# Pacing of the routed-row scatters on the gpsimd queue, and the order of the vector engine's per-batch routing and second-norm stages

A Trainium2 kernel in raw Bass, reviewed for correctness before it was run.

## The reference

~~~python
import numpy as np
import jax
import jax.numpy as jnp
def _softmax(x, axis=-1):
    return jax.nn.softmax(x, axis=axis)
def _gelu(x):
    return jax.nn.gelu(x, approximate=True)
def _silu(x):
    return jax.nn.silu(x)
def _sigmoid(x):
    return jax.nn.sigmoid(x)
def _layernorm(x, axis=-1, eps=1e-05):
    m = jnp.mean(x, axis=axis, keepdims=True)
    v = jnp.var(x, axis=axis, keepdims=True)
    return (x - m) / jnp.sqrt(v + eps)
def _scatter_add(tgt, idx, src, axis=0):
    return tgt.at[idx].add(src)
def _segment_sum(src, seg, n):
    return jax.ops.segment_sum(src, seg, n)
kernel_name = 'mk_vit_tower_d1_tok_img768_r4_592249'
def setup_inputs(seed: int=0):
    np.random.seed(seed)
    _w = jnp.asarray
    def _rec_inputs():
        import jax
        import jax.numpy as jnp
        _rk = jax.random.key(seed)
        x = -0.000596345 + 1.00056 * jax.random.normal(jax.random.fold_in(_rk, 1), (8, 3, 64, 64), jnp.float32)
        return x
    x = _rec_inputs()
    def _L0_tok_setup():
        import jax, jax.numpy as jnp
        import numpy as np
        B = 16
        IMG = 64
        CH = 3
        EMBED = 64
        GP = 16
        PRE = [1, 2, 4]
        N_LEVELS = 3
        FUSED = EMBED * N_LEVELS
        def hilbert_flat_indices(n):
            t = np.arange(n * n, dtype=np.int64)
            x = np.zeros(n * n, dtype=np.int64)
            y = np.zeros(n * n, dtype=np.int64)
            s = 1
            while s < n:
                rx = 1 & t // 2
                ry = 1 & (t ^ rx)
                swap = ry == 0
                flip = swap & (rx == 1)
                x = np.where(flip, s - 1 - x, x)
                y = np.where(flip, s - 1 - y, y)
                x2 = np.where(swap, y, x)
                y2 = np.where(swap, x, y)
                x, y = (x2, y2)
                x = x + s * rx
                y = y + s * ry
                t = t // 4
                s *= 2
            return y * n + x
        def _level(x, idx, W, b, p, gp):
            Bsz, C, H, _ = x.shape
            h = H // p
            t = x.reshape(Bsz, C, h, p, h, p).transpose(0, 2, 4, 3, 5, 1).reshape(Bsz, h * h, p * p * C)
            t = t[:, idx]
            t = t.reshape(Bsz, h * h // gp, gp * p * p * C)
            return t @ W.T + b
        def _interp_linear(x, n_out):
            L = x.shape[1]
            pos = (jnp.arange(n_out, dtype=jnp.float32) + 0.5) * (L / n_out) - 0.5
            pos = jnp.clip(pos, 0.0, L - 1)
            i0 = jnp.floor(pos).astype(jnp.int32)
            i1 = jnp.minimum(i0 + 1, L - 1)
            w = (pos - i0).astype(x.dtype)
            return x[:, i0] * (1.0 - w)[None, :, None] + x[:, i1] * w[None, :, None]
        key = jax.random.key(seed)
        ks = jax.random.split(key, 9)
        inp = {'x': jax.random.normal(ks[0], (B, CH, IMG, IMG), jnp.float32)}
        for i, p in enumerate(PRE):
            din = CH * p * p * GP
            inp[f'W{i}'] = jax.random.normal(ks[1 + 2 * i], (EMBED, din), jnp.float32) * din ** (-0.5)
            inp[f'b{i}'] = jax.random.normal(ks[2 + 2 * i], (EMBED,), jnp.float32) * 0.02
        inp['Wf'] = jax.random.normal(ks[7], (FUSED, FUSED), jnp.float32) * FUSED ** (-0.5)
        inp['bf'] = jax.random.normal(ks[8], (FUSED,), jnp.float32) * 0.02
        for i, p in enumerate(PRE):
            inp[f'idx{i}'] = jnp.asarray(hilbert_flat_indices(IMG // p), jnp.int32)
        return inp
    _L0_tok_all = _L0_tok_setup()
    _L0_tok_in = {k: v for k, v in _L0_tok_all.items() if k in ('W0', 'b0', 'W1', 'b1', 'W2', 'b2', 'Wf', 'bf', 'idx0', 'idx1', 'idx2')}
    del _L0_tok_all
    def _L0_attn_setup():
        import jax, jax.numpy as jnp
        import numpy as np
        EPS = 1e-06
        H = 12
        def _phi(x):
            return jax.nn.elu(x) + 1.0
        key = jax.random.key(seed)
        k1, k2, k3 = jax.random.split(key, 3)
        B, N, D = (32, 256, 192)
        x = jax.random.normal(k1, (B, N, D), dtype=jnp.float32)
        W_qkv = jax.random.normal(k2, (D, 3 * D), dtype=jnp.float32) * D ** (-0.5)
        W_out = jax.random.normal(k3, (D, D), dtype=jnp.float32) * D ** (-0.5)
        b_out = jnp.zeros((D,), dtype=jnp.float32)
        return {'x': x, 'W_qkv': W_qkv, 'W_out': W_out, 'b_out': b_out}
    _L0_attn_all = _L0_attn_setup()
    _L0_attn_in = {k: v for k, v in _L0_attn_all.items() if k in ('W_qkv', 'W_out', 'b_out')}
    del _L0_attn_all
    def _L0_ffn_setup():
        import jax, jax.numpy as jnp
        import numpy as np
        E = 16
        K = 4
        H = 192
        I = 384
        LIMIT = 7.0
        ALPHA = 1.702
        EPS = 1e-05
        def rmsnorm(x, scale):
            xf = x.astype(jnp.float32)
            inv = jax.lax.rsqrt(jnp.mean(xf * xf, axis=-1, keepdims=True) + EPS)
            return (xf * inv).astype(x.dtype) * scale
        def swiglu(x, limit=LIMIT, alpha=ALPHA):
            x_glu = x[..., ::2]
            x_lin = x[..., 1::2]
            x_glu = jnp.minimum(x_glu, limit)
            x_lin = jnp.clip(x_lin, -limit, limit)
            return x_glu * jax.nn.sigmoid(alpha * x_glu) * (x_lin + 1.0)
        key = jax.random.key(seed)
        ks = jax.random.split(key, 7)
        s = 0.02
        return {'x': jax.random.normal(ks[0], (2, 256, H), dtype=jnp.float32), 'norm_scale': jnp.ones((H,), dtype=jnp.float32), 'gate_w': jax.random.normal(ks[1], (E, H), dtype=jnp.float32) * s, 'gate_b': jnp.zeros((E,), dtype=jnp.float32), 'mlp1_w': jax.random.normal(ks[2], (E, 2 * I, H), dtype=jnp.float32) * s, 'mlp1_b': jax.random.normal(ks[3], (E, 2 * I), dtype=jnp.float32) * s, 'mlp2_w': jax.random.normal(ks[4], (E, H, I), dtype=jnp.float32) * s, 'mlp2_b': jax.random.normal(ks[5], (E, H), dtype=jnp.float32) * s}
    _L0_ffn_all = _L0_ffn_setup()
    _L0_ffn_in = {k: v for k, v in _L0_ffn_all.items() if k in ('norm_scale', 'gate_w', 'gate_b', 'mlp1_w', 'mlp1_b', 'mlp2_w', 'mlp2_b')}
    del _L0_ffn_all
    return {'x': x, 'L0_tok_W0': _L0_tok_in['W0'], 'L0_tok_b0': _L0_tok_in['b0'], 'L0_tok_W1': _L0_tok_in['W1'], 'L0_tok_b1': _L0_tok_in['b1'], 'L0_tok_W2': _L0_tok_in['W2'], 'L0_tok_b2': _L0_tok_in['b2'], 'L0_tok_Wf': _L0_tok_in['Wf'], 'L0_tok_bf': _L0_tok_in['bf'], 'L0_tok_idx0': _L0_tok_in['idx0'], 'L0_tok_idx1': _L0_tok_in['idx1'], 'L0_tok_idx2': _L0_tok_in['idx2'], 'L0_attn_W_qkv': _L0_attn_in['W_qkv'], 'L0_attn_W_out': _L0_attn_in['W_out'], 'L0_attn_b_out': _L0_attn_in['b_out'], 'L0_ffn_norm_scale': _L0_ffn_in['norm_scale'], 'L0_ffn_gate_w': _L0_ffn_in['gate_w'], 'L0_ffn_gate_b': _L0_ffn_in['gate_b'], 'L0_ffn_mlp1_w': _L0_ffn_in['mlp1_w'], 'L0_ffn_mlp1_b': _L0_ffn_in['mlp1_b'], 'L0_ffn_mlp2_w': _L0_ffn_in['mlp2_w'], 'L0_ffn_mlp2_b': _L0_ffn_in['mlp2_b']}
def reference(x, L0_tok_W0, L0_tok_b0, L0_tok_W1, L0_tok_b1, L0_tok_W2, L0_tok_b2, L0_tok_Wf, L0_tok_bf, L0_tok_idx0, L0_tok_idx1, L0_tok_idx2, L0_attn_W_qkv, L0_attn_W_out, L0_attn_b_out, L0_ffn_norm_scale, L0_ffn_gate_w, L0_ffn_gate_b, L0_ffn_mlp1_w, L0_ffn_mlp1_b, L0_ffn_mlp2_w, L0_ffn_mlp2_b):
    import jax
    import jax.numpy as jnp
    def _L0_tok_ref(x, W0, b0, W1, b1, W2, b2, Wf, bf, idx0, idx1, idx2):
        import jax, jax.numpy as jnp
        import numpy as np
        B = 16
        IMG = 64
        CH = 3
        EMBED = 64
        GP = 16
        PRE = [1, 2, 4]
        N_LEVELS = 3
        FUSED = EMBED * N_LEVELS
        def hilbert_flat_indices(n):
            t = np.arange(n * n, dtype=np.int64)
            x = np.zeros(n * n, dtype=np.int64)
            y = np.zeros(n * n, dtype=np.int64)
            s = 1
            while s < n:
                rx = 1 & t // 2
                ry = 1 & (t ^ rx)
                swap = ry == 0
                flip = swap & (rx == 1)
                x = np.where(flip, s - 1 - x, x)
                y = np.where(flip, s - 1 - y, y)
                x2 = np.where(swap, y, x)
                y2 = np.where(swap, x, y)
                x, y = (x2, y2)
                x = x + s * rx
                y = y + s * ry
                t = t // 4
                s *= 2
            return y * n + x
        def _level(x, idx, W, b, p, gp):
            Bsz, C, H, _ = x.shape
            h = H // p
            t = x.reshape(Bsz, C, h, p, h, p).transpose(0, 2, 4, 3, 5, 1).reshape(Bsz, h * h, p * p * C)
            t = t[:, idx]
            t = t.reshape(Bsz, h * h // gp, gp * p * p * C)
            return t @ W.T + b
        def _interp_linear(x, n_out):
            L = x.shape[1]
            pos = (jnp.arange(n_out, dtype=jnp.float32) + 0.5) * (L / n_out) - 0.5
            pos = jnp.clip(pos, 0.0, L - 1)
            i0 = jnp.floor(pos).astype(jnp.int32)
            i1 = jnp.minimum(i0 + 1, L - 1)
            w = (pos - i0).astype(x.dtype)
            return x[:, i0] * (1.0 - w)[None, :, None] + x[:, i1] * w[None, :, None]
        Ws = [(idx0, W0, b0, PRE[0]), (idx1, W1, b1, PRE[1]), (idx2, W2, b2, PRE[2])]
        outs = [_level(x, idx, W, b, p, GP) for idx, W, b, p in Ws]
        n_tokens = outs[0].shape[1]
        outs = [outs[0]] + [_interp_linear(o, n_tokens) for o in outs[1:]]
        y = jnp.concatenate(outs, axis=-1)
        return y @ Wf.T + bf
    def _L0_attn_ref(x, W_qkv, W_out, b_out):
        import jax, jax.numpy as jnp
        import numpy as np
        EPS = 1e-06
        H = 12
        def _phi(x):
            return jax.nn.elu(x) + 1.0
        B, N, D = x.shape
        d = D // H
        x_ = jnp.pad(x, ((0, 0), (0, 1), (0, 0)))
        qkv = x_ @ W_qkv
        q, k, v = jnp.split(qkv, 3, axis=-1)
        q = q.reshape(B, N + 1, H, d)
        k = k.reshape(B, N + 1, H, d)
        v = v.reshape(B, N + 1, H, d)
        q = _phi(q)
        k = _phi(k)
        kv = jnp.einsum('bshd,bshm->bhdm', k, v)
        z = 1.0 / (jnp.einsum('blhd,bhd->blh', q, k.sum(axis=1)) + EPS)
        out = jnp.einsum('blhd,bhdm,blh->blhm', q, kv, z)
        out = out.reshape(B, N + 1, D)
        out = out @ W_out + b_out
        return out[:, :-1, :]
    def _L0_ffn_ref(x, norm_scale, gate_w, gate_b, mlp1_w, mlp1_b, mlp2_w, mlp2_b):
        import jax, jax.numpy as jnp
        import numpy as np
        E = 16
        K = 4
        H = 192
        I = 384
        LIMIT = 7.0
        ALPHA = 1.702
        EPS = 1e-05
        def rmsnorm(x, scale):
            xf = x.astype(jnp.float32)
            inv = jax.lax.rsqrt(jnp.mean(xf * xf, axis=-1, keepdims=True) + EPS)
            return (xf * inv).astype(x.dtype) * scale
        def swiglu(x, limit=LIMIT, alpha=ALPHA):
            x_glu = x[..., ::2]
            x_lin = x[..., 1::2]
            x_glu = jnp.minimum(x_glu, limit)
            x_lin = jnp.clip(x_lin, -limit, limit)
            return x_glu * jax.nn.sigmoid(alpha * x_glu) * (x_lin + 1.0)
        B, T, _ = x.shape
        t = rmsnorm(x, norm_scale)
        g = jnp.einsum('bth,eh->bte', t, gate_w) + gate_b
        top_vals, top_idx = jax.lax.top_k(g, K)
        route_w = jax.nn.softmax(top_vals, axis=-1)
        t_flat = t.reshape(B * T, H)
        idx_flat = top_idx.reshape(B * T, K)
        w_flat = route_w.reshape(B * T, K)
        onehot = jax.nn.one_hot(idx_flat, E, dtype=t_flat.dtype)
        comb = jnp.einsum('nke,nk->ne', onehot, w_flat)
        h = jnp.einsum('nh,ech->nec', t_flat, mlp1_w) + mlp1_b
        a = swiglu(h)
        y = jnp.einsum('nec,ehc->neh', a, mlp2_w) + mlp2_b
        out_flat = jnp.einsum('neh,ne->nh', y, comb)
        return x + out_flat.reshape(B, T, H)
    h = _L0_tok_ref(x, L0_tok_W0, L0_tok_b0, L0_tok_W1, L0_tok_b1, L0_tok_W2, L0_tok_b2, L0_tok_Wf, L0_tok_bf, L0_tok_idx0, L0_tok_idx1, L0_tok_idx2)
    h = h + _L0_attn_ref(_layernorm(h, axis=-1), L0_attn_W_qkv, L0_attn_W_out, L0_attn_b_out)
    h = h + _L0_ffn_ref(_layernorm(h, axis=-1), L0_ffn_norm_scale, L0_ffn_gate_w, L0_ffn_gate_b, L0_ffn_mlp1_w, L0_ffn_mlp1_b, L0_ffn_mlp2_w, L0_ffn_mlp2_b)
    return h
_drawn_inputs = setup_inputs
def setup_inputs(seed=0):
    import zlib
    import numpy as np
    out = dict(_drawn_inputs(seed))
    spreads = {'L0_attn_b_out': (0.0, 0.1), 'L0_ffn_norm_scale': (1.0, 0.6), 'L0_ffn_gate_b': (0.0, 0.8)}
    factors = {'L0_tok_b0': 2.902,
     'L0_tok_b1': 3.075,
     'L0_tok_b2': 2.955,
     'L0_ffn_gate_w': 3.867,
     'L0_ffn_mlp1_w': 3.491,
     'L0_ffn_mlp1_b': 8.0,
     'L0_ffn_mlp2_w': 3.403,
     'L0_ffn_mlp2_b': 8.0}
    for name, (base, spread) in spreads.items():
        noise = np.random.default_rng([zlib.crc32(name.encode()), seed]).standard_normal(out[name].shape)
        drawn = base * np.exp(spread * noise) if base else spread * noise
        out[name] = jnp.asarray(drawn.astype(out[name].dtype))
    for name, factor in factors.items():
        out[name] = (out[name] * factor).astype(out[name].dtype)
    return out
~~~

## The kernel before

This version passed the check below.

Parts that the change does not touch are left out, as marked.

~~~python
import numpy as np
import concourse.bass as bass
from concourse import mybir
from contextlib import ExitStack
F32 = mybir.dt.float32
F16 = mybir.dt.float16
I32 = mybir.dt.int32
U32 = mybir.dt.uint32
ALU = mybir.AluOpType
ACT = mybir.ActivationFunctionType
AX = mybir.AxisListType
P = 128
NB, NTOK, D = 8, 256, 192
NT = NB * NTOK // P
ROWS = NB * NTOK
D1 = D - P
EMB, GP, CH = 64, 16, 3
HD = 16
NH, NH0 = D // HD, P // HD
HW = HD + 1
ND0 = NH0 * HW
NDW = NH * HW
QW = 2 * P
NE, TOPK, HID = 16, 4, 384
QT = ROWS // P
TILES = ROWS * TOPK // P + NE - 1
STEPS = TILES
RING = 8
ROWC = D1 + 5
CAP = ROWS + P
HC = HID // P
ROWW = D + NE + 1
BUFS = 4
S1 = 2.0 ** 9
S2 = 2.0 ** 9
SA = 2.0 ** 9
SQ = 2.0 ** 9
LN_EPS, RMS_EPS, ATT_EPS = 1e-5, 1e-5, 1e-6
LIMIT, ALPHA = 7.0, 1.702
SIGMAX = float(1.0 / (1.0 + np.exp(-np.float64(LIMIT * ALPHA))))
MAGIC = 1597463007.0
def build(nc, x0, x1, x2, idx, w0t, w1t, w2t, wft, bcol, wqk, wo, gw, gb, m1a, m1c, m2, sraw,
          c32, c16, p1, p2, pads, out):
    with ExitStack() as ctx:
        def sb(name, shape, dt=F32):
            return ctx.enter_context(nc.sbuf_tensor(name, shape, dt))
        def sem(name):
            return ctx.enter_context(nc.semaphore(name))
        xs = nc.dram_tensor("xs", [NE * CAP + P, ROWW], F32, kind="Internal").ap()
        acc_odd = nc.dram_tensor("acc_odd", [ROWS + P, D], F32, kind="Internal").ap()
# ... lines 51 to 67 left out
        BC = sb("BC", [P, 2])
        WA = sb("WA", [P, 2 * (QW + 2 * D) + 2 * D])
        WQK = WA[:, 0:2 * (QW + 2 * D)].rearrange("p (k n) -> p k n", k=2)
        WO = WA[:, 2 * (QW + 2 * D):2 * (QW + 2 * D) + 2 * D].rearrange("p (k n) -> p k n", k=2)
        WQK16 = sb("WQK16", [P, 4, QW + 2 * D], F16)
        GW = sb("GW", [P, 2, NE])
        GS = sb("GS", [P, 2, NE])
        GS16 = sb("GS16", [P, 4, NE], F16)
        GB = sb("GB", [P, NE])
        lz = sb("lz", [P, D])
        h_all = sb("h_all", [P, NT, D])
        RW = 11136
        R = sb("R", [P, RW])
# ... lines 81 to 97 left out
        G = 2 * HID
# ... lines 99 to 146 left out
        assert mark[0] <= RW - 2 * ROWS
        rowb = carve([BUFS, 2, ROWW])
        rows = rowb.rearrange("p s t n -> p (s t n)").bitcast(F16).rearrange("p (s t n) -> p s t n", s=BUFS, t=2)
        att, zz = carve([2, D]), carve([2, 2 * NH])
        attT = carve([2, 256])
# ... lines 152 to 158 left out
        Mx, Mall = carve([NT, NE], F16), carve([NB, NE], F16)
        sl_i = carve([BUFS, 8], I32)
        mark[0] = tail
        cnt_i, cnt, tt_e = carve([NE], I32), carve([6, NE]), carve([6])
# ... lines 163 to 172 left out
        pairs = [ctx.enter_context(nc.psum_tensor(f"pair{k}", [P, 2, 512], F32)) for k in range(4)]
# ... lines 174 to 186 left out
        s_by = sem("s_by_batch"); s_x = sem("s_level_matmul"); s_xe = sem("s_level_copied_by_vector"); s_xa = sem("s_level_copied_by_scalar")
        s_ms = sem("s_constants_set")
        s_h = sem("s_h_matmul"); s_he = sem("s_h_copied")
        s_dv = sem("s_vector_chain")
        s_hn = sem("s_hn"); s_hh = sem("s_hn_high"); s_hr = sem("s_hn_rows"); s_hnt = sem("s_hn_transposed"); s_hnte = sem("s_hnT_copied")
        s_kv = sem("s_kv"); s_q = sem("s_q"); s_ke = sem("s_k_parts"); s_qe = sem("s_q_parts")
        s_phk = sem("s_phi_k"); s_phq = sem("s_phi_q")
        s_stt = sem("s_state"); s_kvm = sem("s_state_masked"); s_nd = sem("s_num_den"); s_atr = sem("s_att_rows"); s_att_t = sem("s_att_transposed")
        s_att = sem("s_attT_copied"); s_o = sem("s_attention_out"); s_h2 = sem("s_h2")
        s_tp = sem("s_tp"); s_th = sem("s_high_rows"); s_tpt = sem("s_tp_transposed"); s_tpte = sem("s_tpT_copied")
        s_ga = sem("s_gate"); s_row = sem("s_rows_ready")
        s_z = sem("s_zero_rows"); s_zd = sem("s_zeros_stored")
        s_mv = sem("s_second_statistics"); s_rr = sem("s_second_roots")
        s_gs = sem("s_gate_weights_scaled"); s_gc = sem("s_gates_copied"); s_ah = sem("s_attention_weights_high"); s_al = sem("s_attention_weights_low")
        s_nx = sem("s_top_negated"); s_ex = sem("s_top_exp"); s_cb = sem("s_comb_ready")
        s_mr = sem("s_members"); s_ma = sem("s_members_summed"); s_rp = sem("s_rank"); s_ru = sem("s_rank_used"); s_sl = sem("s_slots")
        s_idr = sem("s_row_numbers"); s_sct = [sem(f"s_rows_scattered{k}") for k in range(BUFS)]
        s_cn = sem("s_counts"); s_pr = sem("s_pad_starts"); s_pad = sem("s_pads_stored")
        s_base = sem("s_base"); s_based = sem("s_base_stored")
        s_tabt = sem("s_table_columns"); s_tabp = sem("s_table_row"); s_tab = sem("s_table_ready")
        s_gr = [sem(f"s_tile_loaded{k}") for k in range(RING)]
        s_tr = sem("s_tile_transposed"); s_tc = sem("s_tile_copied"); s_l1 = sem("s_hidden"); s_sg = sem("s_sigmoid")
        s_lin = sem("s_linear_clipped"); s_u = sem("s_gated"); s_a = sem("s_a"); s_at = sem("s_a_transposed"); s_ahi = sem("s_a_high"); s_alo = sem("s_a_low")
        s_l2 = sem("s_y"); s_y = sem("s_y_weighted"); s_sc = [sem(f"s_scattered{k}") for k in range(2)]
        s_fin = sem("s_final")
        block = ctx.enter_context(nc.Block())
        def wait(eng, s, v):
            if v > 0:
                eng.wait_ge(s, v)
        NCONST = 3 * 16
        def store_pads(eng, experts):
            eng.wait_ge(s_pr, 1)
            for e in experts:
                a = eng.value_load(prow[0:1, e:e + 1], min_val=0, max_val=NE * CAP - P)
                eng.dma_start(xs[bass.ds(a, P), :], pads).then_inc(s_pad, 16)
        @block.sync
        def _(sp):
            sp.dma_start(idx_sb[:, :], idx).then_inc(s_idx, 16)
            sp.dma_start(C32[:, :], c32).then_inc(s_c, 16)
            sp.dma_start(C16[:, :], c16).then_inc(s_c, 16)
            sp.dma_start(srow_raw[:, :], sraw).then_inc(s_c, 16)
            def load_expert(e):
                a, c, d = raw(e)
                sp.dma_start(a, m1a[e, :, :]).then_inc(s_raw[e], 16)
                sp.dma_start(c[0:D1, :], m1c[e, 0:D1, :]).then_inc(s_raw[e], 16)
                sp.dma_start(c[D1:ROWC, :], m1c[e, D1:ROWC, :]).then_inc(s_raw[e], 16)
                sp.dma_start(d, m2[e, :, :]).then_inc(s_raw[e], 16)
            for e in range(NE - 3):
                load_expert(e)
            sp.dma_start(WQK, wqk.rearrange("(k p) n -> p k n", p=P)).then_inc(s_aw, 16)
            sp.dma_start(GW[:, :, :], gw.rearrange("(k p) n -> p k n", p=P)).then_inc(s_aw, 16)
            sp.dma_start(GB[:, :], gb).then_inc(s_aw, 16)
            sp.dma_start(WO[:, 0, :], wo[0:P, :]).then_inc(s_aw, 16)
            sp.dma_start(WO[0:D1 + 1, 1, :], wo[P:D + 1, :]).then_inc(s_aw, 16)
            load_expert(NE - 3)
            load_expert(NE - 2)
            sp.wait_ge(s_by, 2)
            sp.wait_ge(s_x, 6)
            load_expert(NE - 1)
            sp.wait_ge(s_lo, NE)
            sp.dma_start(W1s[D1:P, :, 2, :], W1s[0:D1, :, 2, :]).then_inc(s_dup, 16)
            sp.wait_ge(s_z, 1)
            for t in range(NT + 1):
                sp.dma_start(acc_odd[t * P:(t + 1) * P, :], lz[:, :]).then_inc(s_zd, 16)
            sp.dma_start(out[ROWS:ROWS + P, :], lz[:, :]).then_inc(s_zd, 16)
            sp.dma_start(xs[NE * CAP:NE * CAP + P, :], pads).then_inc(s_pad, 16)
            ov = out[0:ROWS, :].rearrange("(t p) n -> p t n", p=P)
            for b in range(NB):
                sp.wait_ge(s_base, b + 1)
                sp.dma_start(ov[:, 2 * b:2 * b + 2, :], h_all[:, 2 * b:2 * b + 2, :]).then_inc(s_based, 16)
            store_pads(sp, range(0, NE // 2))
            sp.wait_ge(s_tab, 1)
            sp.wait_ge(s_pad, 16 * (NE + 1))
            for k in range(BUFS):
                sp.wait_ge(s_sct[k], 16 * 8 * NB // BUFS)
            for t in range(STEPS):
                off = sp.value_load(tab[0:1, 1, t:t + 1], min_val=0, max_val=NE * CAP)
                if t >= RING:
                    sp.wait_ge(s_sc[t % 2], 16 * ((t - RING) // 2 + 1))
                sp.dma_start(Gr32[:, t % RING, :], xs[bass.ds(off, P), :]).then_inc(s_gr[t % RING], 16)
        @block.gpsimd
        def _(po):
            po.memset(lz[:, :], 0.0).then_inc(s_z, 1)
            po.wait_ge(s_z, 1)
            po.memset(CT1[D1:D1 + 1, :], 1.0).then_inc(s_ms, 1)
            po.wait_ge(s_ms, 1)
            po.wait_ge(s_idx, 16)
            def take(dst, src, col, s):
                po.indirect_dma_start(out=dst, out_offset=None, in_=src,
                                      in_offset=bass.IndirectOffsetOnAxis(ap=idx_sb[:, col:col + 1], axis=0)).then_inc(s, 16)
            for j in range(2):
                take(G2w[:, 384 * j:384 * (j + 1)], x2, 40 + j, s_g2)
            for j in range(8):
                take(G1w[:, 96 * j:96 * (j + 1)], x1, 32 + j, s_g1)
            for k in range(2):
                for j in range(16):
                    q = 16 * k + j
                    take(G0w[:, 24 * q:24 * (q + 1)], x0, q, s_g0[k])
            po.wait_ge(s_h, 1)
            po.wait_ge(s_lo, NE)
            po.memset(vx[:, :, :, :], 1.0).then_inc(s_ms, 1)
            po.wait_ge(s_ms, 2)
            po.wait_ge(s_h, NB)
            po.memset(attT[D1:D1 + 1, 1, :], 1.0).then_inc(s_ms, 1)
            po.wait_ge(s_ms, 3)
            po.memset(Mall[:, 0, :], 0.0).then_inc(s_ma, 1)
            for b in range(NB):
                q = b % BUFS
                po.wait_ge(s_sl, b + 1)
                po.tensor_copy(rowb[:, q, :, D + NE:D + NE + 1].bitcast(I32),
                               idx_sb[:, 42 + 2 * b:42 + 2 * b + 2].rearrange("p (t n) -> p t n", n=1)).then_inc(s_idr, 1)
                po.wait_ge(s_idr, b + 1)
                for j in range(2):
                    for k in range(TOPK):
                        n = TOPK * j + k
                        po.indirect_dma_start(out=xs, out_offset=bass.IndirectOffsetOnAxis(ap=sl_i[:, q, n:n + 1], axis=0),
                                              in_=rowb[:, q, j, :], in_offset=None).then_inc(s_sct[q], 16)
            po.wait_ge(s_tab, 1)
            for k in range(BUFS):
                po.wait_ge(s_sct[k], 16 * 8 * NB // BUFS)
            po.memset(Cb[D1:67, :, :], 1.0).then_inc(s_ms, 1)
            po.wait_ge(s_zd, 16 * (NT + 2))
            po.wait_ge(s_based, 16 * NB)
            for t in range(STEPS):
                po.wait_ge(s_y, t + 1)
                wait(po, s_sc[t % 2], 16 * (t // 2))
                li = Gr32[:, t % RING, D + NE:D + NE + 1].bitcast(I32)
                po.indirect_dma_start(out=(out, acc_odd)[t % 2], out_offset=bass.IndirectOffsetOnAxis(ap=li, axis=0),
                                      in_=yv[:, t % 4, :], in_offset=None, compute_op=ALU.add).then_inc(s_sc[t % 2], 16)
            for k in range(2):
                po.wait_ge(s_sc[k], 16 * ((STEPS + 1 - k) // 2))
            po.dma_start(out[0:ROWS, :], acc_odd[0:ROWS, :], accum_op=ALU.add, max_dma_last_dim=4096).then_inc(s_fin, 16)
            po.wait_ge(s_fin, 16)
        chain = {}
        def link(eng, ins):
            chain["n"] = chain.get("n", 0) + 1
            ins.then_inc(s_dv, 1)
            eng.wait_ge(s_dv, chain["n"])
        @block.vector
        def _(ve):
            ve.wait_ge(s_c, NCONST)
            ve.tensor_scalar(srow[:, :], srow_raw[:, 0:3], S1, None, ALU.mult).then_inc(s_sr, 1)
            ve.wait_ge(s_sr, 1)
            def low(e):
                a, c, d = raw(e)
                ve.wait_ge(s_hi, e + 1)
                ve.scalar_tensor_tensor(out=W1s[:, e, 1, :], in0=a, scalar=srow[:, 0:1],
                                        in1=W1s[:, e, 0, :], op0=ALU.mult, op1=ALU.subtract)
                ve.scalar_tensor_tensor(out=W1s[0:ROWC, e, 3, :], in0=c, scalar=srow[0:ROWC, 1:2],
                                        in1=W1s[0:ROWC, e, 2, :], op0=ALU.mult, op1=ALU.subtract)
                ve.scalar_tensor_tensor(out=W2s[:, e, 1, :], in0=d, scalar=S2,
                                        in1=W2s[:, e, 0, :], op0=ALU.mult, op1=ALU.subtract).then_inc(s_lo, 1)
            def copy_split(dst, k, n, h):
                ve.wait_ge(s_x, n)
                ve.tensor_copy(dst[:, :, 4 * k:4 * k + 4, :],
                               bank[k][0:96, :].rearrange("p (b h g) -> p h b g", b=4, h=h)).then_inc(s_xe, 1)
            def by_batch0(k):
                ve.wait_ge(s_by, 1)
                ve.wait_ge(s_g0[k], 16 * 16)
                ve.tensor_copy(B0r[:, k].rearrange("p b (j c) -> p j b c", j=16), G0[:, k]).then_inc(s_by, 1)
            def copy_x0(k):
                ve.wait_ge(s_x, 15 + 4 * k)
                ve.tensor_copy(X0T[:, 0, :], bank[0][0:48, :]).then_inc(s_xe, 1)
            def copy_level0(k):
                ve.wait_ge(s_x, 16 + 4 * k)
                ve.tensor_scalar(CT0v[0:EMB, 0:4, k, :], l0bank[0][0:EMB, :].rearrange("p (b t) -> p b t", b=4),
                                 BC[0:EMB, 0:1], None, ALU.add).then_inc(s_xe, 1)
            ve.wait_ge(s_g2, 32)
            ve.tensor_copy(B2r.rearrange("p b (j f) -> p j b f", j=2), G2).then_inc(s_by, 1)
            low(0)
            copy_split(XT2, 0, 1, 8)
            copy_split(XT2, 1, 2, 8)
            low(1)
            ve.wait_ge(s_x, 3)
            ve.tensor_copy(o2, bank[2][:, 0:64]).then_inc(s_xe, 1)
            low(2)
            ve.wait_ge(s_g1, 16 * 8)
            ve.tensor_copy(B1r.rearrange("p b (j f) -> p j b f", j=8), G1).then_inc(s_by, 1)
            low(3)
            copy_split(XT1, 0, 4, 2)
            copy_split(XT1, 1, 5, 2)
            low(4)
            ve.wait_ge(s_x, 6)
            ve.tensor_copy(o1, bank[2][:, 0:256].rearrange("p (b e) -> p b e", b=4)).then_inc(s_xe, 1)
            for e in range(5, 10):
                low(e)
            by_batch0(0)
            low(10)
            copy_x0(0)
            low(11)
            copy_level0(0)
            low(12)
            ve.wait_ge(s_aw, 16 * 5)
            ve.tensor_scalar(GS[:, 0, :], GW[:, 0, :], srow_raw[:, 0:1], None, ALU.mult)
            ve.tensor_scalar(GS[:, 1, :], GW[:, 1, :], srow_raw[:, 3:4], None, ALU.mult).then_inc(s_gs, 1)
            ve.wait_ge(s_ah, 1)
            ve.scalar_tensor_tensor(out=WQK16[:, 1, :], in0=WQK[:, 0, :], scalar=SQ, in1=WQK16[:, 0, :],
                                    op0=ALU.mult, op1=ALU.subtract)
            ve.scalar_tensor_tensor(out=WQK16[0:D1, 3, :], in0=WQK[0:D1, 1, :], scalar=SQ, in1=WQK16[0:D1, 2, :],
                                    op0=ALU.mult, op1=ALU.subtract)
            ve.scalar_tensor_tensor(out=GS16[:, 1, :], in0=GS[:, 0, :], scalar=SQ, in1=GS16[:, 0, :],
                                    op0=ALU.mult, op1=ALU.subtract)
            ve.scalar_tensor_tensor(out=GS16[0:D1, 3, :], in0=GS[0:D1, 1, :], scalar=SQ, in1=GS16[0:D1, 2, :],
                                    op0=ALU.mult, op1=ALU.subtract).then_inc(s_al, 1)
            low(13)
            by_batch0(1)
            low(14)
            copy_x0(1)
            copy_level0(1)
            low(15)
            ve.wait_ge(s_lo, NE)
            def rsqrt(y, v, s0):
                link(ve, ve.tensor_scalar(y.bitcast(I32), v.bitcast(I32), -0.5, MAGIC, ALU.mult, ALU.add))
                for _ in range(3):
                    link(ve, ve.scalar_tensor_tensor(out=s0, in0=y, scalar=-0.5, in1=v, op0=ALU.mult, op1=ALU.mult))
                    link(ve, ve.tensor_tensor(s0, s0, y, ALU.mult))
                    link(ve, ve.scalar_tensor_tensor(out=y, in0=s0, scalar=1.5, in1=y, op0=ALU.add, op1=ALU.mult))
            def first_statistics(b0, b1):
                t0, t1 = 2 * b0, 2 * b1
                for t in range(t0, t1):
                    ve.wait_ge(s_he, t // 2 + 1)
                    ins = ve.bn_stats(bst[:, t, :], h_all[:, t, :])
                link(ve, ins)
                for t in range(t0, t1):
                    ins = ve.bn_aggr(mv[:, t, :], bst[:, t, :])
                link(ve, ins)
                link(ve, ve.tensor_scalar(ve1[:, t0:t1], mv[:, t0:t1, 1], LN_EPS, None, ALU.add))
                rsqrt(rs1[:, t0:t1], ve1[:, t0:t1], nw[:, t0:t1])
            def normalise(b):
                p = b % 2
                wait(ve, s_hr, b)
# ... lines 418 to 451 left out
                link(ve, ve.tensor_scalar(z, nd[:, :, HD], ATT_EPS, None, ALU.add))
                link(ve, ve.reciprocal(z, z))
                wait(ve, s_att_t, b)
                ve.tensor_tensor(att.rearrange("p t (h d) -> p (t h) d", d=HD), nd[:, :, 0:HD],
                                 z.rearrange("p (g d) -> p g d", d=1).broadcast_to([P, 2 * NH, HD]),
                                 ALU.mult).then_inc(s_atr, 1)
            def second_statistics(b):
                h2 = h_all[:, 2 * b:2 * b + 2, :]
                ve.wait_ge(s_o, b + 1)
                link(ve, ve.tensor_tensor(h2, h2, bank[6][:, 0:2 * D].rearrange("p (t n) -> p t n", t=2), ALU.add))
                for j in range(2):
                    ins = ve.bn_stats(bst[:, 2 * b + j, :], h_all[:, 2 * b + j, :])
                ins.then_inc(s_h2, 1)
                ve.wait_ge(s_h2, b + 1)
                for j in range(2):
                    ins = ve.bn_aggr(mv2[:, 2 * b + j, :], bst[:, 2 * b + j, :])
                ins.then_inc(s_mv, 1)
            def roots(b):
                p = b % 2
                var, mean = mv2[:, 2 * b:2 * b + 2, 1], mv2[:, 2 * b:2 * b + 2, 0]
                f = "p a t -> p (a t)"
                y, v = rr[:, p, :, :].rearrange(f), vv[:, p, :, :].rearrange(f)
                s0, s1, s2 = nw2[:, p, 0, :], nw2[:, p, 1, :], nw2[:, p, 2, :]
                ve.wait_ge(s_mv, b + 1)
                wait(ve, s_base, b - 1)
                link(ve, ve.tensor_scalar(vv[:, p, 0, :], var, LN_EPS, None, ALU.add))
                link(ve, ve.scalar_tensor_tensor(out=vv[:, p, 1, :], in0=vv[:, p, 0, :], scalar=RMS_EPS, in1=var,
                                                 op0=ALU.mult, op1=ALU.add))
                rsqrt(y, v, s0)
                ve.scalar_tensor_tensor(out=s1[:, 0:2], in0=mean, scalar=-1.0, in1=rr[:, p, 0, :],
                                        op0=ALU.mult, op1=ALU.mult)
                ve.tensor_scalar(s2[:, 0:2], rr[:, p, 0, :], 1.0, None, ALU.add).then_inc(s_rr, 1)
            def second_norm(b):
                p = b % 2
                ve.wait_ge(s_rr, b + 1)
                wait(ve, s_th, b)
                for j in range(2):
                    ins = ve.tensor_scalar(tp[:, j, :], h_all[:, 2 * b + j, :], mv2[:, 2 * b + j, 0:1],
                                           rr[:, p, 1, j:j + 1], ALU.subtract, ALU.mult)
                ins.then_inc(s_tp, 1)
            def low_rows(b):
                ve.wait_ge(s_th, b + 1)
                r2 = rows[:, b % BUFS, :, :]
                ve.tensor_tensor(r2[:, :, D:D + D1], tp[:, :, P:D], r2[:, :, P:D], ALU.subtract)
                ve.tensor_tensor(r2[:, :, D + D1:2 * D], tp[:, :, 0:P], r2[:, :, 0:P], ALU.subtract).then_inc(s_row, 1)
            def gates(b):
                ve.wait_ge(s_ga, b + 1)
                ve.scalar_tensor_tensor(out=g_all[:, 2 * b:2 * b + 2, :],
                                        in0=bank[7][:, 384:416].rearrange("p (t e) -> p t e", t=2), scalar=1.0 / SQ,
                                        in1=GB[:, :].rearrange("p (t e) -> p t e", t=1).broadcast_to([P, 2, NE]),
                                        op0=ALU.mult, op1=ALU.add).then_inc(s_gc, 1)
            full = [P, 2, TOPK, NE]
            def choose(b):
                p = b % 2
                ve.wait_ge(s_gc, b + 1)
                for j in range(2):
                    ins = ve.max(mx8[:, j, :], g_all[:, 2 * b + j, :])
                link(ve, ins)
                for j in range(2):
                    ins = ve.max_index(ix8[:, j, :], mx8[:, j, :], g_all[:, 2 * b + j, :])
                ve.tensor_tensor(ew[:, p, :, :], mx8[:, :, 0:TOPK], mx8[:, :, 0:1].broadcast_to([P, 2, TOPK]),
                                 ALU.subtract).then_inc(s_nx, 1)
                link(ve, ins)
                link(ve, ve.tensor_copy(ixf[:, :, :], ix8[:, :, 0:TOPK]))
                link(ve, ve.tensor_tensor(oh[:, p], iota16.rearrange("p (a k e) -> p a k e", a=1, k=1).broadcast_to(full),
                                          ixf[:, :, :].rearrange("p t (k e) -> p t k e", e=1).broadcast_to(full), ALU.is_equal))
                with nc.allow_low_precision(reason="sums of zeros and one one are exact"):
                    ve.tensor_reduce(Mx[:, 2 * b:2 * b + 2, :], oh[:, p].rearrange("p t k e -> p t e k"), AX.X,
                                     ALU.add).then_inc(s_mr, 1)
                if b < NB - 1:
                    ve.wait_ge(s_mr, b + 1)
                    ve.wait_ge(s_ma, 2 * b + 1)
                    ve.tensor_tensor(Mall[:, b + 1, :], Mall[:, b, :], Mx[:, 2 * b, :], ALU.add).then_inc(s_ma, 1)
                    ve.wait_ge(s_ma, 2 * b + 2)
                    ve.tensor_tensor(Mall[:, b + 1, :], Mall[:, b + 1, :], Mx[:, 2 * b + 1, :], ALU.add).then_inc(s_ma, 1)
            def weights(b):
                p = b % 2
                ve.wait_ge(s_ex, b + 1)
                link(ve, ve.tensor_reduce(es[:, :], ew[:, p, :, :], AX.X, ALU.add))
                link(ve, ve.reciprocal(es[:, :], es[:, :]))
                link(ve, ve.scalar_tensor_tensor(out=ew[:, p, :, :], in0=ew[:, p, :, :], scalar=1.0 / (SA * S2),
                                                 in1=es[:, :].rearrange("p (t k) -> p t k", k=1).broadcast_to([P, 2, TOPK]),
                                                 op0=ALU.mult, op1=ALU.mult))
                link(ve, ve.tensor_tensor(ohw[:, :, :, :], oh[:, p],
                                          ew[:, p, :, :].rearrange("p t (k e) -> p t k e", e=1).broadcast_to(full), ALU.mult))
                ve.tensor_reduce(rowb[:, b % BUFS, :, D:D + NE], ohw[:, :, :, :].rearrange("p t k e -> p t e k"), AX.X,
                                 ALU.add).then_inc(s_cb, 1)
                ve.wait_ge(s_cb, b + 1)
            def slots(b):
                p = b % 2
                ve.wait_ge(s_rp, b + 1)
                ranks = bank[5][:, 416:416 + 2 * NE].rearrange("p (t k e) -> p t k e", t=2, k=1).broadcast_to(full)
                ve.tensor_tensor(ohw[:, :, :, :], oh[:, p], ranks, ALU.mult).then_inc(s_ru, 1)
                ve.wait_ge(s_ru, b + 1)
                with nc.allow_low_precision(reason="whole numbers below 65536"):
                    ve.tensor_reduce(sl_i[:, b % BUFS, :].rearrange("p (t k) -> p t k", t=2), ohw[:, :, :, :], AX.X,
                                     ALU.add).then_inc(s_sl, 1)
                ve.wait_ge(s_sl, b + 1)
            first_statistics(0, 2)
            normalise(0)
            low_normal(0)
            normalise(1)
            low_normal(1)
            first_statistics(2, 4)
            phi_k(0)
            phi_q(0)
            for s in range(NB):
                if s + 2 < NB:
                    normalise(s + 2)
                mask_state(s)
                if s + 2 < NB:
                    low_normal(s + 2)
                if s >= 1:
                    second_statistics(s - 1)
                divide(s)
                if s >= 1:
                    roots(s - 1)
                if s >= 3:
                    weights(s - 3)
                    slots(s - 3)
                if s == 0:
                    first_statistics(4, NB)
                if s + 1 < NB:
                    phi_k(s + 1)
                    phi_q(s + 1)
                if s >= 2:
                    gates(s - 2)
                if s >= 1:
                    second_norm(s - 1)
                if 2 <= s < NB - 1:
                    choose(s - 2)
                if s >= 1:
                    low_rows(s - 1)
            second_statistics(NB - 1)
            roots(NB - 1)
            choose(NB - 3)
            second_norm(NB - 1)
            weights(NB - 3)
            slots(NB - 3)
            low_rows(NB - 1)
            gates(NB - 2)
            choose(NB - 2)
            weights(NB - 2)
            slots(NB - 2)
            gates(NB - 1)
            choose(NB - 1)
            ve.wait_ge(s_cn, 1)
            ve.tensor_tensor(prow[:, :], bank[3][0:1, 0:NE], capb[0:1, :], ALU.add).then_inc(s_pr, 1)
            weights(NB - 1)
            slots(NB - 1)
            link(ve, ve.tensor_scalar(cnt[:, 0, :], bank[3][:, 0:NE], 127.0, None, ALU.add))
            link(ve, ve.tensor_copy(cnt_i, cnt[:, 0, :]))
            link(ve, ve.tensor_single_scalar(cnt_i, cnt_i, 7, ALU.logical_shift_right))
            link(ve, ve.tensor_copy(cnt[:, 1, :], cnt_i))
            link(ve, ve.tensor_tensor_scan(cnt[:, 2, :], ones16[:, 0:NE], cnt[:, 1, :], 0.0, ALU.mult, ALU.add))
            ve.tensor_scalar(cnt[:, 4, :], cnt[:, 2, :], pcol, None, ALU.is_le)
            link(ve, ve.tensor_tensor(cnt[:, 3, :], cnt[:, 2, :], cnt[:, 1, :], ALU.subtract))
            ve.tensor_reduce(tt_e[:, 0:1], cnt[:, 4, :], AX.X, ALU.add)
            link(ve, ve.scalar_tensor_tensor(out=cnt[:, 5, :], in0=cnt[:, 3, :], scalar=float(-P), in1=capb,
                                             op0=ALU.mult, op1=ALU.add))
            ve.tensor_scalar(cnt[:, 0, :], iota16, tt_e[:, 0:1], None, ALU.is_equal)
            ve.tensor_scalar(tt_e[:, 1:2], tt_e[:, 0:1], float(NE - 1), None, ALU.min)
            link(ve, ve.tensor_scalar(tt_e[:, 4:5], tt_e[:, 0:1], float(NE), None, ALU.is_lt))
            link(ve, ve.tensor_tensor(cnt[:, 0, :], cnt[:, 0, :], cnt[:, 5, :], ALU.mult))
            link(ve, ve.tensor_reduce(tt_e[:, 3:4], cnt[:, 0, :], AX.X, ALU.add))
            link(ve, ve.tensor_scalar(tt_e[:, 3:4], tt_e[:, 3:4], offcol, None, ALU.add))
            ve.tensor_scalar(tt_e[:, 2:3], tt_e[:, 3:4], tt_e[:, 4:5], float(NE * CAP), ALU.mult, ALU.add).then_inc(s_tabt, 1)
            ve.wait_ge(s_tabp, 1)
            ve.tensor_copy(tab.rearrange("p a t -> p (a t)"), bank[2][0:1, 0:2 * P]).then_inc(s_tab, 1)
            def gated(t):
                p = t % 2
                ve.wait_ge(s_l1, t + 1)
                ve.tensor_scalar(lin[:, p, :], bank[2 + 2 * p][:, 0:HID], (LIMIT + 1) * S1, (1 - LIMIT) * S1,
                                 ALU.min, ALU.max).then_inc(s_lin, 1)
                ve.wait_ge(s_sg, t + 1)
                ve.wait_ge(s_lin, t + 1)
                ve.scalar_tensor_tensor(out=uu[:, p, :], in0=bank[1 + 2 * p][:, 0:HID], scalar=LIMIT * S1,
                                        in1=lin[:, p, :], op0=ALU.min, op1=ALU.mult).then_inc(s_u, 1)
            def times_sigmoid(t):
                p = t % 2
                ve.wait_ge(s_u, t + 1)
                ve.scalar_tensor_tensor(out=av[:, p, :], in0=sg[:, p, :], scalar=SIGMAX, in1=uu[:, p, :],
                                        op0=ALU.min, op1=ALU.mult).then_inc(s_a, 1)
            def low_half(t):
                p = t % 2
                ve.wait_ge(s_ahi, t + 1)
                ve.scalar_tensor_tensor(out=al[:, p, :], in0=bank[6][:, 0:HID], scalar=SA / (S1 * S1),
                                        in1=ah[:, p, :], op0=ALU.mult, op1=ALU.subtract).then_inc(s_alo, 1)
            for t in range(-2, STEPS - 1):
                if t + 2 < STEPS:
                    gated(t + 2)
                if t + 1 >= 0:
                    low_half(t + 1)
                if t + 2 < STEPS:
                    times_sigmoid(t + 2)
        @block.scalar
        def _(ac):
            for dst, src in ((W2T, w2t.rearrange("(h p) e -> p h e", p=96)), (W1T, w1t.rearrange("(h p) e -> p h e", p=96)),
                             (W0T, w0t), (P1, p1), (P2, p2), (BC[:, :], bcol), (WF0[:, :], wft[0:P, :]),
                             (WF1[:, :], wft[P:D + 1, :])):
                ac.dma_start(dst, src).then_inc(s_lw, 16)
            ac.wait_ge(s_sr, 1)
            def high(e):
                a, c, d = raw(e)
                ac.wait_ge(s_raw[e], 64)
                wait(ac, s_lo, e - 1)
                ac.activation(W1s[:, e, 0, :], a, ACT.Copy, scale=srow[:, 0:1])
                ac.activation(W1s[0:ROWC, e, 2, :], c, ACT.Copy, scale=srow[0:ROWC, 2:3])
                ac.activation(W2s[:, e, 0, :], d, ACT.Copy, scale=S2).then_inc(s_hi, 1)
            def copy_level2(k):
                ac.wait_ge(s_x, 7 + k)
                ac.activation(CT1[0:EMB, 512 * k:512 * k + 512], bank[3 + k % 2][0:EMB, :], ACT.Identity,
                              bias=BC[0:EMB, 1:2]).then_inc(s_xa, 1)
            def copy_level1(k):
                ac.wait_ge(s_x, 11 + k)
                ac.activation(CT0[EMB:P, 512 * k:512 * k + 512].rearrange("p (j n) -> p j n", j=2),
                              l1pair[k % 2][EMB:P, :, 0:256], ACT.Identity, bias=BC[EMB:P, 0:1]).then_inc(s_xa, 1)
            def copy_x0(k):
                ac.wait_ge(s_x, 17 + 4 * k)
                ac.activation(X0T[:, 1, :], bank[1][0:48, :], ACT.Copy).then_inc(s_xa, 1)
            def copy_level0(k):
                ac.wait_ge(s_x, 18 + 4 * k)
                ac.activation(CT0v[0:EMB, 4:8, k, :], l0bank[1][0:EMB, :].rearrange("p (b t) -> p b t", b=4),
                              ACT.Identity, bias=BC[0:EMB, 0:1]).then_inc(s_xa, 1)
            for e in range(4):
                high(e)
            for k in range(4):
                high(4 + k)
                copy_level2(k)
            high(8)
            copy_level1(0)
            copy_level1(1)
            high(9)
            copy_level1(2)
            copy_level1(3)
            high(10)
# ... lines 688 to 739 left out
            def high_rows(b):
                p = b % 2
                ac.wait_ge(s_tp, b + 1)
                wait(ac, s_sct[b % BUFS], 16 * 8 * (b // BUFS))
                ac.activation(rows[:, b % BUFS, :, 0:D], tp, ACT.Copy).then_inc(s_th, 1)
            def copy_tpT(b):
                p = b % 2
# ... lines 747 to 824 left out
        def _(pe):
# ... lines 826 to 891 left out
            def tp_transposes(b):
# ... lines 893 to 895 left out
                for j in range(2):
                    for c in range(3):
                        ins = pe.transpose(tptb[:, 256 * c + P * j:256 * c + P * (j + 1)],
                                           rows[:, b % BUFS, j, P * c:P * (c + 1)], ident16)
                ins.then_inc(s_tpt, 1)
            def kv(b):
# ... lines 902 to 1101 left out
def kernel(x, L0_tok_W0, L0_tok_b0, L0_tok_W1, L0_tok_b1, L0_tok_W2, L0_tok_b2, L0_tok_Wf, L0_tok_bf,
# ... lines 1103 to 1109 left out
    A = _np.asarray
# ... lines 1111 to 1169 left out
    p1 = _np.tile(interpolation(64), (2, 1))
# ... lines 1171 to 1182 left out
    aps = {k: nc.dram_tensor(f"in_{k}", v.shape, _mybir.dt.from_np(v.dtype), kind="ExternalInput").ap()
           for k, v in arrays.items()}
    out = nc.dram_tensor("out", (ROWS + P, D), F32, kind="ExternalOutput").ap()
# ... lines 1186 to 1189 left out
~~~

## The change

Each batch scatters eight blocks of 128 routed rows into `xs`. The change paces these indirect DMAs from the gpsimd queue so that about two per batch are in flight, instead of queueing all eight at once. On the vector engine, `weights(s - 3)` and `slots(s - 3)` move ahead of `roots(s - 1)`, so the slot numbers that release a batch's scatters are ready earlier and the paced scatters start sooner.

~~~diff
--- before.py
+++ after.py
@@ -298,8 +298,10 @@
                 po.wait_ge(s_idr, b + 1)
                 for j in range(2):
                     for k in range(TOPK):
                         n = TOPK * j + k
+                        if n >= 2:
+                            po.wait_ge(s_sct[q], 16 * 8 * (b // BUFS) + 16 * (n - 1))
                         po.indirect_dma_start(out=xs, out_offset=bass.IndirectOffsetOnAxis(ap=sl_i[:, q, n:n + 1], axis=0),
                                               in_=rowb[:, q, j, :], in_offset=None).then_inc(s_sct[q], 16)
             po.wait_ge(s_tab, 1)
             for k in range(BUFS):
@@ -563,13 +565,13 @@
                     low_normal(s + 2)
                 if s >= 1:
                     second_statistics(s - 1)
                 divide(s)
-                if s >= 1:
-                    roots(s - 1)
                 if s >= 3:
                     weights(s - 3)
                     slots(s - 3)
+                if s >= 1:
+                    roots(s - 1)
                 if s == 0:
                     first_statistics(4, NB)
                 if s + 1 < NB:
                     phi_k(s + 1)
~~~

## The check

The check is the build for the chip, then a run in the instruction-level simulator with its race detector on. The run must end, and the outputs must be finite and agree with the reference within bounds. The ways it can end:

A. it passes
B. a data race: two accesses to the same memory (SBUF, PSUM or DRAM) that nothing orders, a PSUM bank conflict among them
C. a semaphore race: a wait that different increments can meet, or an increment or clear that is not ordered with a wait and can change what the wait sees
D. deadlock or hang: instructions wait on each other for ever, whether the build finds the cycle, the simulator stops, or the run times out
E. NaN or inf turns up in an output or on the way
F. wrong values: finite, but they differ from the reference by more than the check allows
G. a read of memory that was never written or still holds another tile's data, or an access out of bounds
H. the build refuses the kernel: no space, an operand or instruction that the hardware rules do not allow, or a check of the builder such as low-precision accumulation
I. the chip stops the program with an error

## The review, before the run

**Moved vector stages, deadlock.** `weights(s-3)` waits for `s_ex` and `slots(s-3)` for `s_rp`. Both follow from `choose(s-3)`, which the vector engine ran in step s-1. A cycle would need the scalar or tensor engine to need `s_rr` of batch s-1 before producing them.
- The visible vector-side consumer of `s_rr` is `second_norm`. The scalar code behind `s_base` is not shown.
- That code appears to rewrite `h_all` in place, because sync stores `h_all` after `s_base`. It must therefore follow `second_norm(s-1)`, which came after `weights(s-3)` before the change too. No new cycle is visible.
- `roots(s-1)` still waits for `s_base` at s-2, and nothing moved ahead of it produces less.

**Moved vector stages, data.** `roots` uses `vv`, `rr`, `nw2` and `mv2`. `weights` and `slots` use `es`, `ew`, `oh`, `ohw`, `rowb` and `sl_i`. By name they share nothing.
- `ohw` is guarded by `link`, `s_cb`, `s_ru` and `s_sl`, each waited on.
- The rank read of `bank[5]` is still gated by `s_rp` and released by `s_ru`.
- `link` numbers its increments in emission order, so the `s_dv` values follow the move.
- `second_norm` still has its own `ve.wait_ge(s_rr, b + 1)`.

**Reuse of `rowb` and `sl_i`.** `high_rows(b)` waits for `16 * 8 * (b // BUFS)` on `s_sct[b % BUFS]`, which is every scatter of the earlier rounds. The later chain through `s_th`, the gate, `choose` and `slots` to `s_sl` releases the next round. Round b+4 therefore starts with exactly `128 * ((b + 4) // BUFS)` on that semaphore and nothing in flight.

**Counts of the new waits.** Take b = 0. Before n = 2 the wait is for 16, with 32 issued. Before n = 7 it is for 96, with 112 issued. Every wait can be reached, so gpsimd cannot hang on it. The totals stay 8 × 16 per batch and 256 per semaphore, matching the final waits by sync and gpsimd.

**Meaning of the new waits.** This place deserves the least trust: `po.wait_ge(s_sct[q], 16 * 8 * (b // BUFS) + 16 * (n - 1))`.
- At n = 2, scatters 0 and 1 are both in flight and both increment the same `s_sct[q]`. The threshold 16 is one scatter's worth out of a possible 32.
- Scatter 0 complete meets it. So does scatter 1 complete, or eight engine increments from each.
- At n = 3 the threshold is 32 with 48 possible, and the ambiguity continues to n = 7. That makes six such waits per batch and 48 over eight batches.
- The Trainium skill's DMA page says that DMAs on one queue are not ordered in completion, and that two in flight on one semaphore let a partial threshold pass before the earlier one has landed.

No visible data access relies on the partial value. The destinations are distinct slots, `rowb` is only read, and full drains precede reuse. Wrong values are therefore unlikely, but the wait itself can be met by different increments, which a race detector over semaphores can report.

The rest of the kernel avoids this form:
- The final scatter loop also keeps two in flight, but uses two semaphores, `s_sc[t % 2]`, and waits for everything issued on that one.
- Tile loads use one semaphore per ring slot.
- The gathers use `s_g2`, `s_g1` and `s_g0[k]`, each waited on at its full total, although all run from one gpsimd queue.
- `s_aw`, `s_zd`, `s_based` and `s_pad` are waited on at full totals.

Before the change, `s_sct` was also waited on only at full totals. A pass would need the detector to treat these gpsimd DMAs as completing in order, and nothing in the code supports that.

**Numerics, shapes, operands.** No arithmetic, layout, dtype or allocation changed, and the added instruction is an ordinary wait.

Chances: A 16%, B 3%, C 76%, D 3%, E 0.3%, F 0.7%, G 0.4%, H 0.4%, I 0.2%.

Forecast: C

## The result

The version failed with a semaphore race.

~~~text
SemaphoreRace: Pool (I-1613) waits for semaphore $178 s_rows_scattered0 >= 16, which can be met by Pool (I-1607) (incremented it to 16) and also by Pool (I-1610) (incremented it to 32): on hardware the wait may pass after either.
~~~

## The repair

A later version passed the same check. Against the failing version:

~~~diff
--- before.py
+++ after.py
@@ -194,19 +194,19 @@
         s_stt = sem("s_state"); s_kvm = sem("s_state_masked"); s_nd = sem("s_num_den"); s_atr = sem("s_att_rows"); s_att_t = sem("s_att_transposed")
         s_att = sem("s_attT_copied"); s_o = sem("s_attention_out"); s_h2 = sem("s_h2")
         s_tp = sem("s_tp"); s_th = sem("s_high_rows"); s_tpt = sem("s_tp_transposed"); s_tpte = sem("s_tpT_copied")
         s_ga = sem("s_gate"); s_row = sem("s_rows_ready")
         s_z = sem("s_zero_rows"); s_zd = sem("s_zeros_stored")
         s_mv = sem("s_second_statistics"); s_rr = sem("s_second_roots")
         s_gs = sem("s_gate_weights_scaled"); s_gc = sem("s_gates_copied"); s_ah = sem("s_attention_weights_high"); s_al = sem("s_attention_weights_low")
         s_nx = sem("s_top_negated"); s_ex = sem("s_top_exp"); s_cb = sem("s_comb_ready")
         s_mr = sem("s_members"); s_ma = sem("s_members_summed"); s_rp = sem("s_rank"); s_ru = sem("s_rank_used"); s_sl = sem("s_slots")
-        s_idr = sem("s_row_numbers"); s_sct = [sem(f"s_rows_scattered{k}") for k in range(BUFS)]
+        s_idr = sem("s_row_numbers"); s_sct = [sem(f"s_rows_scattered{k}") for k in range(2)]
         s_cn = sem("s_counts"); s_pr = sem("s_pad_starts"); s_pad = sem("s_pads_stored")
         s_base = sem("s_base"); s_based = sem("s_base_stored")
         s_tabt = sem("s_table_columns"); s_tabp = sem("s_table_row"); s_tab = sem("s_table_ready")
         s_gr = [sem(f"s_tile_loaded{k}") for k in range(RING)]
         s_tr = sem("s_tile_transposed"); s_tc = sem("s_tile_copied"); s_l1 = sem("s_hidden"); s_sg = sem("s_sigmoid")
         s_lin = sem("s_linear_clipped"); s_u = sem("s_gated"); s_a = sem("s_a"); s_at = sem("s_a_transposed"); s_ahi = sem("s_a_high"); s_alo = sem("s_a_low")
         s_l2 = sem("s_y"); s_y = sem("s_y_weighted"); s_sc = [sem(f"s_scattered{k}") for k in range(2)]
         s_fin = sem("s_final")
         block = ctx.enter_context(nc.Block())
@@ -251,20 +251,20 @@
             sp.dma_start(out[ROWS:ROWS + P, :], lz[:, :]).then_inc(s_zd, 16)
             sp.dma_start(xs[NE * CAP:NE * CAP + P, :], pads).then_inc(s_pad, 16)
             ov = out[0:ROWS, :].rearrange("(t p) n -> p t n", p=P)
             for b in range(NB):
                 sp.wait_ge(s_base, b + 1)
                 sp.dma_start(ov[:, 2 * b:2 * b + 2, :], h_all[:, 2 * b:2 * b + 2, :]).then_inc(s_based, 16)
             store_pads(sp, range(0, NE // 2))
             sp.wait_ge(s_tab, 1)
             sp.wait_ge(s_pad, 16 * (NE + 1))
-            for k in range(BUFS):
-                sp.wait_ge(s_sct[k], 16 * 8 * NB // BUFS)
+            for k in range(2):
+                sp.wait_ge(s_sct[k], 16 * 4 * NB)
             for t in range(STEPS):
                 off = sp.value_load(tab[0:1, 1, t:t + 1], min_val=0, max_val=NE * CAP)
                 if t >= RING:
                     sp.wait_ge(s_sc[t % 2], 16 * ((t - RING) // 2 + 1))
                 sp.dma_start(Gr32[:, t % RING, :], xs[bass.ds(off, P), :]).then_inc(s_gr[t % RING], 16)
         @block.gpsimd
         def _(po):
             po.memset(lz[:, :], 0.0).then_inc(s_z, 1)
             po.wait_ge(s_z, 1)
@@ -293,25 +293,24 @@
             for b in range(NB):
                 q = b % BUFS
                 po.wait_ge(s_sl, b + 1)
                 po.tensor_copy(rowb[:, q, :, D + NE:D + NE + 1].bitcast(I32),
                                idx_sb[:, 42 + 2 * b:42 + 2 * b + 2].rearrange("p (t n) -> p t n", n=1)).then_inc(s_idr, 1)
                 po.wait_ge(s_idr, b + 1)
                 for j in range(2):
                     for k in range(TOPK):
                         n = TOPK * j + k
-                        if n >= 2:
-                            po.wait_ge(s_sct[q], 16 * 8 * (b // BUFS) + 16 * (n - 1))
+                        wait(po, s_sct[n % 2], 16 * (4 * b + n // 2))
                         po.indirect_dma_start(out=xs, out_offset=bass.IndirectOffsetOnAxis(ap=sl_i[:, q, n:n + 1], axis=0),
-                                              in_=rowb[:, q, j, :], in_offset=None).then_inc(s_sct[q], 16)
+                                              in_=rowb[:, q, j, :], in_offset=None).then_inc(s_sct[n % 2], 16)
             po.wait_ge(s_tab, 1)
-            for k in range(BUFS):
-                po.wait_ge(s_sct[k], 16 * 8 * NB // BUFS)
+            for k in range(2):
+                po.wait_ge(s_sct[k], 16 * 4 * NB)
             po.memset(Cb[D1:67, :, :], 1.0).then_inc(s_ms, 1)
             po.wait_ge(s_zd, 16 * (NT + 2))
             po.wait_ge(s_based, 16 * NB)
             for t in range(STEPS):
                 po.wait_ge(s_y, t + 1)
                 wait(po, s_sc[t % 2], 16 * (t // 2))
                 li = Gr32[:, t % RING, D + NE:D + NE + 1].bitcast(I32)
                 po.indirect_dma_start(out=(out, acc_odd)[t % 2], out_offset=bass.IndirectOffsetOnAxis(ap=li, axis=0),
                                       in_=yv[:, t % 4, :], in_offset=None, compute_op=ALU.add).then_inc(s_sc[t % 2], 16)
@@ -736,19 +735,20 @@
                 ac.activation(rq, bank[3], ACT.Relu, scale=1.0 / SQ).then_inc(s_qe, 1)
             def copy_attT(b):
                 ac.wait_ge(s_att_t, b + 1)
                 wait(ac, s_o, b)
                 ac.activation(attT[:, 0, :], bank[6][:, 0:256], ACT.Copy)
                 ac.activation(attT[0:D1, 1, :], bank[6][0:D1, 256:512], ACT.Copy).then_inc(s_att, 1)
             def high_rows(b):
                 p = b % 2
                 ac.wait_ge(s_tp, b + 1)
-                wait(ac, s_sct[b % BUFS], 16 * 8 * (b // BUFS))
+                for k in range(2):
+                    wait(ac, s_sct[k], 16 * 4 * (b - BUFS + 1))
                 ac.activation(rows[:, b % BUFS, :, 0:D], tp, ACT.Copy).then_inc(s_th, 1)
             def copy_tpT(b):
                 p = b % 2
                 ac.wait_ge(s_tpt, b + 1)
                 wait(ac, s_ga, b - 1)
                 ac.activation(tpT[:, p, :, :].rearrange("p c n -> p (c n)"), tptb, ACT.Copy).then_inc(s_tpte, 1)
             def base(b):
                 p = b % 2
                 for j in range(2):
~~~

## Which parts matter

Each of these was run through the same check:

- the repair without its part at lines 203 to 203 (from `s_idr = sem("s_row_numbers"); s_sct = [sem(f"s_rows_scattered{k}") for`) of the failing version: passed the check
- only the part of the repair at lines 203 to 203 (from `s_idr = sem("s_row_numbers"); s_sct = [sem(f"s_rows_scattered{k}") for`) of the failing version: was refused by the build ("IndexError: list index out of range /   line 1188, in kernel: build(nc, out=out, **aps) /   line 222, in build: @block.sync")
- only the part of the repair at lines 302 to 308 (from `if n >= 2:`) of the failing version: deadlocked ("DeadlockException: Deadlock detected! / simulate(): machine quiescent with 16 timeline(s) still parked — deadlock: /   core 0 I-162: parked on SemWait { wait: SyncWait { sync_type: semaphore, id: 185, ant_name: Some("s_base"), wait_mode: sem_ge_imm, wait_value: Some(7), wait_reg: None }, receive_overhead_ns: 0 }")
- the repair without its part at lines 260 to 261 (from `for k in range(BUFS):`) of the failing version: was refused by the build ("IndexError: list index out of range /   line 1188, in kernel: build(nc, out=out, **aps) /   line 222, in build: @block.sync")
- the repair without its part at lines 302 to 308 (from `if n >= 2:`) of the failing version: was refused by the build ("IndexError: list index out of range /   line 1189, in kernel: build(nc, out=out, **aps) /   line 267, in build: @block.gpsimd")
- the repair without its part at lines 745 to 745 (from `wait(ac, s_sct[b % BUFS], 16 * 8 * (b // BUFS))`) of the failing version: was refused by the build ("IndexError: list index out of range /   line 1187, in kernel: build(nc, out=out, **aps) /   line 648, in build: @block.scalar")

## Why

The fault is in the pacing added on gpsimd:

`if n >= 2:`
`po.wait_ge(s_sct[q], 16 * 8 * (b // BUFS) + 16 * (n - 1))`

All eight scatters of a batch increment the one semaphore `s_sct[q]`. Beyond the total of the earlier rounds on that semaphore, the wait before scatter n therefore asks for 16(n-1) when 16n has been issued. It asks for all but one scatter's worth without saying which one may be missing.

The message pins the first instance. A threshold of 16 on `s_rows_scattered0` needs q = 0, `b // BUFS` = 0 and n = 2, so b = 0, n = 2. Two increments of that semaphore precede it, from n = 0 (to 16) and n = 1 (to 32). These match I-1607 and I-1610, and the waiter matches I-1613. Gpsimd does not wait between the two scatters, so either can finish first, and the count of 16 identifies neither. The same form recurs for n = 3 to 7 (32 of 48 up to 96 of 112) and in every batch, 48 waits in all. The message names only one of them.

The cure is in the scatter loop of the repair:

`wait(po, s_sct[n % 2], 16 * (4 * b + n // 2))`

The scatter now increments `s_sct[n % 2]`. Before scatter n of batch b, exactly 4b + n//2 scatters have been issued on that semaphore, and the wait asks for all of them. Each semaphore then has at most one scatter in flight, and the pair has at most two. The threshold identifies the completion it stands for, so this is a cure and does not merely quiet the checker. The final scatter loop with `s_sc[t % 2]` already had this form. The pacing now also spans batches.

The other changed waits follow from the new indexing. The final drains on sync and gpsimd become 16·4·8 = 512 on each of two semaphores. `high_rows(b)` must know that batch b-4 and everything before it is done, which is 4(b-3) scatters per semaphore, or `16 * 4 * (b - BUFS + 1)`.

The part runs agree:
- Leaving the semaphore list at `BUFS` entries passes, so shrinking it is not needed; two semaphores simply stay unused.
- Shrinking the list without changing one of its users fails the build with `list index out of range`. Those runs show that the edits depend on each other and do not test the race.
- The scatter-loop part alone reports no semaphore race and deadlocks. The old wait in `high_rows(6)` is on `s_sct[2]` for 128, and nothing increments `s_sct[2]` any more. The one parked instruction that the message prints waits for `s_base` >= 7, which in the printed code is sync's store loop at b = 6. That fits a scalar engine stopped in `high_rows(6)` before it reaches `base(6)`. The order of calls on the scalar engine and the increment of `s_base` are not printed, so this link is an inference. Sync's own old drain of `s_sct[2]` and `s_sct[3]` comes later in its code and would also never be met.

The moved `weights(s - 3)` and `slots(s - 3)` stay in the passing version, so the move does not by itself cause the failure.

The evidence does not settle whether waiting for `16 * n` on the old `s_sct[q]`, with one scatter in flight, would also pass (not run). It also does not show whether the pacing pays off in time.

## On a chip

By the Trainium skill's DMA page, two DMAs in flight on one semaphore can fill a partial threshold between them, so on a chip the wait could pass with neither scatter complete and more than two left in flight. In the printed code no data depends on that partial count: `rowb` is only read by the scatters, and its reuse and the reads of `xs` wait for full totals. Looser pacing is therefore the only harm visible, and no chip run is shown.

## The review in hindsight

The review was right, and it named both the line and the first failing trip. The deciding step was to set each threshold against what had been issued: "The threshold 16 is one scatter's worth out of a possible 32." It then asked whether anything ordered the two scatters and found nothing.

It separated this from data safety by noting that reuse and the final drains wait for full totals. That is why it chose a semaphore race over wrong values or a data race.

Its comparison with `s_sc[t % 2]` pointed at the form the repair later took. Its closing of the vector reorder was confirmed, since the passing version keeps that move.

## What to carry to other kernels

When a change lets several DMAs run ahead on one semaphore, write down the value issued so far beside every wait threshold. If several of those DMAs can be in flight together, a threshold that asks for only some of them does not say which has finished, even when all are issued from one queue. To keep at most N in flight, rotate N semaphores and, before issuing on one again, wait on it for everything already issued on it. Then recompute every other wait on those semaphores, because one stale index or total can deadlock the kernel.
